# A change to a kernel

A Trainium2 kernel in Tile for eight cores. Each change is traced through the code before it is run; then its result is given, and at the end why.

## The inputs

From the reference program:

~~~python
kernel_name = 'mk_prb_d1_jaxref_r4_faa65b'
~~~

The reference program's inputs, by name, type and shape, before any split over the cores:

~~~text
L0_attn_x: bfloat16 [16, 512, 256]
L0_attn_Wq: bfloat16 [512, 256]
L0_attn_Wkv_down: bfloat16 [64, 256]
L0_attn_Wk_up: bfloat16 [512, 64]
L0_attn_Wv_up: bfloat16 [512, 64]
L0_attn_Wo: bfloat16 [256, 512]
L0_ffn_w_gate: bfloat16 [704, 256]
L0_ffn_w_up: bfloat16 [704, 256]
L0_ffn_w_down: bfloat16 [256, 704]
~~~

## The kernel

This version passes the check below.

~~~python
import concourse.bass as bass
from concourse import mybir
from concourse.kernels.custom_comms.mesh import tile_mesh_allgather_device
from concourse.libnrt import PhysicalAddress, get_dma_mask_from_physical, logical_to_physical_core_id
F32 = mybir.dt.float32
F16 = mybir.dt.float16
BF = mybir.dt.bfloat16
I32 = mybir.dt.int32
U16 = mybir.dt.uint16
A = mybir.AluOpType
AF = mybir.ActivationFunctionType
X = mybir.AxisListType.X
ALL = ("core_a", "core_b", "hbm")
GROUPS = [list(range(8))]
NT = 8
NH = 16
P1 = 3
ET = mybir.EngineType
MANUAL = {ET.SP}
STARTUP = {ET.PE, ET.DVE, ET.Activation}
MIDDLE = {ET.SP}
POST = {ET.SP}
NORM_ON_ACT = range(8)
def input_shard_spec():
    return {
        "L0_attn_x": (ALL, None, None),
        "L0_ffn_w_gate": (("core_a", "core_b"), "hbm"),
        "L0_ffn_w_up": (("core_a", "core_b"), "hbm"),
        "L0_ffn_w_down": (ALL, None),
    }
def gather_on_rank0(tc, cc, recv, out, mine):
    for arm in tc.SwitchCoreId([mybir.EngineType.Pool]):
        me = arm.logical % 8
        phys = [logical_to_physical_core_id(arm.logical - me + r, arm.node_id_4, trn_type="TRN2") for r in range(8)]
        masks = [get_dma_mask_from_physical(p, phys[0]) for p in phys]
        to = PhysicalAddress.from_phys(phys[0])
        cc.remote_dma(out[:, me], mine, remote_sem=recv, pid=to.pnc, routing_id=to.rid, dma_engine_mask=masks[me])
        if me == 0:
            cc.wait_inc(recv, sum(m.bit_count() for m in masks), acquire=[out])
def v16(ap):
    return ap.rearrange("p (b j) -> p b j", j=16)
def ajb(ap):
    return ap.rearrange("p (a j b) -> p a j b", a=4, j=16)
def bc(ap):
    return ap.rearrange("p (a b) -> p a b", a=4)[:, :, None, :].to_broadcast([128, 4, 16, 11])
MAGIC = 1.5 * 2.0**22
S14 = 2.0**14
def fp4_round(nc, y):
    yu = y.bitcast(U16)
    nc.vector.tensor_scalar(yu, yu, 255, None, A.add)
    nc.vector.tensor_scalar(yu, yu, 0xFE00, None, A.bitwise_and)
def fp4_exponent(nc, y, e):
    nc.vector.tensor_scalar(e.bitcast(I32), y.bitcast(I32), 0x7F800000, None, A.bitwise_and)
    nc.vector.tensor_scalar(e, e, 1.0, MAGIC, A.max, A.mult)
def fp4_grid(nc, y, e, y3, out, scale_bc):
    nc.gpsimd.tensor_tensor(y, y, e, A.add)
    nc.gpsimd.tensor_tensor(y, y, e, A.subtract)
    return nc.gpsimd.tensor_tensor(out, y3, scale_bc, A.mult)
def kernel(tc, ins, outs):
    nc = tc.nc
    out = outs[0]
    x = ins["L0_attn_x"]
    with (
        tc.sbuf_pool(name="const", bufs=1) as cp,
        tc.sbuf_pool(name="work", bufs=2) as wp,
        tc.sbuf_pool(name="pexp", bufs=3) as ep,
        tc.psum_pool(name="psA", bufs=2) as pA,
        tc.psum_pool(name="psB", bufs=3) as pB,
        tc.psum_pool(name="psC", bufs=3) as pC,
        tc.manual_schedule(engines=MANUAL),
    ):
        due, clock = [], [0]
        def later(n, f, *a):
            due.append((clock[0] + n, f, a))
        def tick():
            now = [d for d in due if d[0] <= clock[0]]
            due[:] = [d for d in due if d[0] > clock[0]]
            for _, f, a in now:
                f(*a)
            clock[0] += 1
        warm = cp.tile([128, 512], BF, name="warm")
        nc.vector.memset(warm[:], 0.0)
        neg = cp.tile([1, 512], F16, name="neg")
        nc.vector.memset(neg[:], -1.0)
        LT = [cp.tile([128, 1024], F16, name=f"LT{i}") for i in range(2)]
        QA = [cp.tile([128, 8, 512], F16, name=f"QA{i}") for i in range(2)]
        LR = [slice(0, 64), slice(64, 128)]
        ZR = [slice(64, 128), slice(0, 64)]
        OR = [slice(64, 65), slice(0, 1)]
        wz = warm[:].bitcast(F16)
        for i, eng in enumerate((nc.vector, nc.gpsimd)):
            eng.memset(LT[i][ZR[i], :], 0.0)
            eng.memset(QA[i][ZR[i], 0:1, :], 0.0)
        def neg_rows():
            for i in range(2):
                nc.sync.dma_start(
                    out=LT[i][OR[i], :].rearrange("p (a n) -> p a n", a=2),
                    in_=neg[:, None, :].to_broadcast([1, 2, 512]),
                )
        def zero_qa(g, n):
            for i in range(2):
                nc.sync.dma_start(out=QA[i][ZR[i], g : g + n, :], in_=wz[ZR[i], None, :].to_broadcast([64, n, 512]))
        xb = cp.tile([128, NT, 256], BF, name="xb")
        xf = x[:, :, :].rearrange("b (t p) d -> p (b t) d", p=128)
        nc.sync.dma_start(out=xb[:, 0:2, :], in_=xf[:, 0:2, :])
        nc.scalar.dma_start(out=xb[:, 2:4, :], in_=xf[:, 2:4, :])
        wkv = cp.tile([64, 256], BF, name="wkv")
        nc.scalar.dma_start(out=wkv[:], in_=ins["L0_attn_Wkv_down"][:, :])
        wk = cp.tile([128, 4, 64], BF, name="wk")
        nc.scalar.dma_start(out=wk[:], in_=ins["L0_attn_Wk_up"][:, :].rearrange("(k p) m -> p k m", p=128))
        wq = cp.tile([128, 4, 256], BF, name="wq")
        nc.scalar.dma_start(out=wq[:], in_=ins["L0_attn_Wq"][:, :].rearrange("(k p) m -> p k m", p=128))
        for i in range(2, 4):
            nc.sync.dma_start(out=xb[:, 2 * i : 2 * i + 2, :], in_=xf[:, 2 * i : 2 * i + 2, :])
        wgu = cp.tile([88, 4, 128], BF, name="wgu")
        nc.sync.dma_start(out=wgu[:, 0:2, :], in_=ins["L0_ffn_w_gate"][:, :].rearrange("(h p) c -> p h c", p=88))
        nc.sync.dma_start(out=wgu[:, 2:4, :], in_=ins["L0_ffn_w_up"][:, :].rearrange("(h p) c -> p h c", p=88))
        wd = cp.tile([32, 704], BF, name="wd")
        nc.sync.dma_start(out=wd[:], in_=ins["L0_ffn_w_down"][:, :])
        neg_rows()
        zero_qa(1, 3)
        wv = cp.tile([128, 4, 64], BF, name="wv")
        nc.sync.dma_start(out=wv[:], in_=ins["L0_attn_Wv_up"][:, :].rearrange("(k p) m -> p k m", p=128))
        wo = cp.tile([128, 2, 512], BF, name="wo")
        nc.sync.dma_start(out=wo[:], in_=ins["L0_attn_Wo"][:, :].rearrange("(k p) m -> p k m", p=128))
        zero_qa(4, 4)
        mhalf = cp.tile([128, 4], F32, name="mhalf")
        nc.vector.memset(mhalf[:], -0.5)
        idf = cp.tile([128, 128], F32, name="idf")
        nc.gpsimd.memset(idf[:], 0.0)
        nc.gpsimd.affine_select(
            out=idf[:], in_=idf[:], compare_op=A.not_equal, fill=1.0, base=0,
            pattern=[[-1, 128]], channel_multiplier=1,
        )
        idh = cp.tile([128, 128], F16, name="idh")
        idb = cp.tile([128, 128], BF, name="idb")
        dummy = cp.tile([128, 4], F32, name="dummy")
        nc.scalar.activation(dummy[:], mhalf[:], AF.Exp)
        Ln = cp.tile([128, NT, 65], F16, name="Ln")
        nc.gpsimd.memset(Ln[:, :, 64:65], 1.0)
        def warm_up(n):
            for _ in range(n):
                pwm = pB.tile([128, 512], F32, name="pwm", tag="B")
                nc.tensor.matmul(pwm[:], warm[:, 0:128], warm[:], start=True, stop=True)
        st = cp.tile([128, NT, 6], F32, name="st")
        mv = cp.tile([128, NT, 2], F32, name="mv")
        rstd = cp.tile([128, NT], F32, name="rstd")
        nmean = cp.tile([128, NT], F32, name="nmean")
        xn = cp.tile([128, NT, 256], F16, name="xn")
        xn32 = cp.tile([128, NT, 256], F32, name="xn32")
        xnT = cp.tile([128, 2, 1024], F16, name="xnT")
        def ln_stats(t0):
            for t in range(t0, t0 + 4):
                nc.vector.bn_stats(st[:, t, :], xb[:, t, :])
                if t > t0:
                    nc.vector.bn_aggr(mv[:, t - 1, :], st[:, t - 1, :])
            nc.vector.bn_aggr(mv[:, t0 + 3, :], st[:, t0 + 3, :])
        def ln_rstd(hb):
            sl = slice(4 * hb, 4 * hb + 4)
            nc.vector.tensor_scalar(rstd[:, sl], mv[:, sl, 1], 1e-5, None, A.add)
            nc.gpsimd.tensor_tensor(rstd[:, sl], rstd[:, sl], mhalf[:], A.pow)
        def ln_xn(t):
            if t >= 4:
                nc.scalar.activation(
                    xn[:, t, :], xb[:, t, :], AF.Identity, bias=nmean[:, t : t + 1], scale=rstd[:, t : t + 1]
                )
                return
            nc.vector.tensor_scalar(xn[:, t, :], xb[:, t, :], mv[:, t, 0:1], rstd[:, t : t + 1], A.subtract, A.mult)
        def ln_nmean(hb):
            sl = slice(4 * hb, 4 * hb + 4)
            nc.vector.scalar_tensor_tensor(nmean[:, sl], mv[:, sl, 0], -1.0, rstd[:, sl], A.mult, A.mult)
        def xn_transpose(hb):
            ts = range(4 * hb, 4 * hb + 4)
            for k in range(2):
                pt = pC.tile([128, 4, 128], F16, name="pt", tag="C")
                for t in ts:
                    nc.tensor.transpose(pt[:, t - 4 * hb, :], xn[:, t, k * 128 : k * 128 + 128], idh[:])
                nc.scalar.copy(xnT[:, k, hb * 512 : hb * 512 + 512], pt[:].rearrange("p a b -> p (a b)"))
        wkvT = cp.tile([128, 2, 128], F16, name="wkvT")
        Mw = cp.tile([128, 2, 4, 128], F16, name="Mw")
        def weights_qk():
            pw = pC.tile([128, 2, 64], BF, name="pw", tag="C")
            for k in range(2):
                nc.tensor.transpose(pw[:, k, :], wkv[:, k * 128 : k * 128 + 128], idb[0:64, 0:64])
            nc.scalar.copy(wkvT[:, :, 0:64], pw[:])
            nc.scalar.copy(wkvT[:, :, 64:128], pw[:])
            for par in range(2):
                pm = pA.tile([128, 2, 4, 64], F32, name="pm", tag="A")
                for mt in range(2):
                    for pr in range(4):
                        nc.tensor.matmul(
                            pm[:, mt, pr, :],
                            wq[64 * par : 64 * par + 64, pr, mt * 128 : mt * 128 + 128],
                            wk[64 * par : 64 * par + 64, pr, :],
                            start=True, stop=True,
                        )
                nc.scalar.mul(Mw[:, :, :, 64 * par : 64 * par + 64], pm[:], 0.125)
        def latents(b):
            tk = slice(b * 512, b * 512 + 512)
            pl = pC.tile([128, 512], F32, name="pl", tag="C")
            for k in range(2):
                nc.tensor.matmul(pl[:], wkvT[:, k, :], xnT[:, k, tk], start=(k == 0), stop=(k == 1))
            nc.vector.tensor_copy(LT[0][0:64, tk], pl[0:64, :])
            return lambda: nc.scalar.copy(LT[1][64:128, tk], pl[64:128, :])
        def latents_n(b):
            pn = pC.tile([128, 4, 64], F32, name="pn", tag="C")
            for t in range(4):
                for k in range(2):
                    nc.tensor.matmul(
                        pn[:, t, :], xnT[:, k, (4 * b + t) * 128 : (4 * b + t + 1) * 128], wkvT[:, k, 0:64],
                        start=(k == 0), stop=(k == 1),
                    )
            nc.scalar.copy(Ln[:, 4 * b : 4 * b + 4, 0:64], pn[:])
        def queries(g, between=None):
            b, pr = divmod(g, 4)
            pq = pC.tile([128, 512], F32, name="pq", tag="C")
            for k in range(2):
                nc.tensor.matmul(
                    pq[:], Mw[:, k, pr, :], xnT[:, k, b * 512 : b * 512 + 512], start=(k == 0), stop=(k == 1)
                )
            nc.scalar.copy(QA[0][0:64, g, :], pq[0:64, :])
            if between:
                between()
            nc.scalar.copy(QA[1][64:128, g, :], pq[64:128, :])
        wguq = cp.tile([88, 4, 128], F16, name="wguq")
        wdq = cp.tile([32, 704], F16, name="wdq")
        wsend = cp.tile([128, 544], F16, name="wsend")
        wall = cp.tile([128, 8, 544], F16, name="wall")
        nc.gpsimd.memset(wsend[64:128, 512:544], 0.0)
        wspec = {
            "gu": (88, 32, wgu[:].rearrange("p a b -> p (a b)")),
            "d": (32, 44, wd[:]),
        }
        wst = {}
        for tag, (P, NB, _) in wspec.items():
            F = NB * 16
            wst[tag] = [
                cp.tile([P, n], d, name=f"w{i}_{tag}") for i, (n, d) in enumerate(((NB, F32), (NB, F32), (F, F16)))
            ]
        def wq_scale(tag):
            P, NB, w = wspec[tag]
            nc.vector.tensor_reduce(wst[tag][0][:], v16(w), X, A.max, apply_absolute_value=True)
        def wq_inv(tag):
            P, NB, w = wspec[tag]
            am, iv, y = wst[tag]
            nc.vector.tensor_scalar(am[:], am[:], S14 / 6.0, 1e-12 * S14, A.mult, A.max)
            nc.vector.reciprocal(iv[:], am[:])
            nc.gpsimd.tensor_tensor(v16(y[:]), v16(w), iv[:, :, None].to_broadcast([P, NB, 16]), A.mult)
        def wq_round(tag):
            am, _, y = wst[tag]
            fp4_round(nc, y[:])
            if tag == "gu":
                nc.gpsimd.tensor_tensor(
                    v16(wguq[:].rearrange("p a b -> p (a b)")), v16(y[:]),
                    am[:, :, None].to_broadcast([88, 32, 16]), A.mult,
                )
            else:
                nc.vector.tensor_tensor(
                    wdq[:].rearrange("p (a j b) -> p a b j", a=4, j=16),
                    y[:].rearrange("p (a b j) -> p a b j", a=4, j=16),
                    am[:].rearrange("p (a b) -> p a b", a=4)[:, :, :, None].to_broadcast([32, 4, 11, 16]), A.mult,
                )
        def send_gu():
            pg = pC.tile([128, 4, 88], F16, name="pg", tag="C")
            for i in range(4):
                nc.tensor.transpose(pg[:, i, :], wguq[:, i, :], idh[0:88, 0:88])
            nc.vector.tensor_copy(
                wsend[:, 0:352].rearrange("p (m j b) -> p m j b", m=2, j=16),
                pg[:].rearrange("p a b -> p (a b)").rearrange("p (m b j) -> p m j b", m=2, j=16),
            )
        def send_d():
            pd = pC.tile([128, 6, 32], F16, name="pd", tag="C")
            for c in range(6):
                n = 128 if c < 5 else 64
                nc.tensor.transpose(pd[0:n, c, :], wdq[:, c * 128 : c * 128 + n], idh[0:32, 0:32])
            ds = wsend[:, 352:544].rearrange("p (c o) -> p c o", c=6)
            nc.vector.tensor_copy(ds[:, 0:5, :], pd[:, 0:5, :])
            nc.vector.tensor_copy(ds[0:64, 5, :], pd[0:64, 5, :])
            later(1, send_all)
        def send_all():
            tile_mesh_allgather_device(tc, wall[:], wsend[:], "R p f -> S p R f", replica_groups=GROUPS)
        wak = wall[:].rearrange("p (a k) n -> p a k n", k=2)
        def w_up(m, k, hf):
            return wak[:, 2 * hf : 2 * hf + 2, k, 176 * m : 176 * m + 176]
        def w_down(c):
            return wall[:, :, 352 + 32 * c : 384 + 32 * c]
        woT = cp.tile([128, 4, 256], BF, name="woT")
        BT = cp.tile([128, 4, 256], F16, name="BT")
        def weights_vo(step):
            if step == 0:
                pwo = pC.tile([128, 4, 256], BF, name="pwo", tag="C")
                for dt_ in range(4):
                    for ot in range(2):
                        nc.tensor.transpose(
                            pwo[:, dt_, ot * 128 : ot * 128 + 128], wo[:, ot, dt_ * 128 : dt_ * 128 + 128], idb[:]
                        )
                nc.scalar.copy(woT[:], pwo[:])
                return
            half = step - 1
            pb = pC.tile([128, 2, 256], F32, name="pb", tag="C")
            for par in range(2):
                ps = slice(64 * par, 64 * par + 64)
                for i in range(2):
                    pr = 2 * half + i
                    nc.tensor.matmul(pb[ps, i, :], wv[ps, pr, :], woT[ps, pr, :], start=True, stop=True)
            nc.scalar.copy(BT[:, 2 * half : 2 * half + 2, :], pb[:])
        xq = cp.tile([128, NT, 256], F16, name="xq")
        xqT = cp.tile([128, 2, 1024], F16, name="xqT")
        def normal_x(t2):
            for t in (t2, t2 + 1):
                nc.scalar.activation(
                    xn32[:, t, :], xb[:, t, :], AF.Identity, bias=nmean[:, t : t + 1], scale=rstd[:, t : t + 1]
                )
        quant_ops = {}
        fl = "p t (b j) -> p (t b) j"
        def quant_x(t2):
            d3 = xn32[:, t2 : t2 + 2, :].rearrange(fl, j=16)
            am = wp.tile([128, 32], F32, name="am_x", bufs=4)
            nc.vector.tensor_reduce(am[:], d3, X, A.max, apply_absolute_value=True)
            later(1, quant_x1, t2, d3, am)
        def quant_x1(t2, d3, am):
            nc.vector.tensor_scalar(am[:], am[:], 1.0 / 6.0, 1e-12, A.mult, A.max)
            later(1, quant_x2, t2, d3, am)
        def quant_x2(t2, d3, am):
            iv = wp.tile([128, 32], F32, name="iv_x", bufs=4)
            nc.vector.reciprocal(iv[:], am[:])
            y = wp.tile([128, 512], F32, name="y_x", bufs=3)
            nc.gpsimd.tensor_tensor(v16(y[:]), d3, iv[:, :, None].to_broadcast([128, 32, 16]), A.mult)
            later(3, quant_x3, t2, am, y)
        def quant_x3(t2, am, y):
            e = wp.tile([128, 512], F32, name="e_x")
            fp4_exponent(nc, y[:], e[:])
            quant_ops[t2] = fp4_grid(
                nc, y[:], e[:], v16(y[:]), xq[:, t2 : t2 + 2, :].rearrange(fl, j=16),
                am[:, :, None].to_broadcast([128, 32, 16]),
            )
            later(5, xq_transpose, t2)
        def xq_transpose(t2):
            px = pC.tile([128, 2, 2, 128], F16, name="px", tag="C")
            for i in range(2):
                for k in range(2):
                    nc.tensor.transpose(px[:, k, i, :], xq[:, t2 + i, k * 128 : k * 128 + 128], idh[:])
            nc.scalar.copy(xqT[:, :, t2 * 128 : t2 * 128 + 256], px[:].rearrange("p k t c -> p k (t c)"))
        On = cp.tile([128, NT, 512], F16, name="On")
        OT = cp.tile([128, 4, 1024], F16, name="OT")
        mcs, PTs, pos_ = {}, {}, {}
        def head(h):
            g, par = divmod(h, 2)
            return g, par, g // 4, g % 4
        def s_max(h, qt):
            g, par, b, pr = head(h)
            if par == 0 and qt == 0:
                mcs[g] = wp.tile([128, 2, 4], F16, name="mc", bufs=3)
            ps = pB.tile([128, 512], F32, name="ps", tag="B")
            nc.tensor.matmul(
                ps[:], QA[par][:, g, qt:512:4], LT[par][:, b * 512 : b * 512 + 512], start=True, stop=True
            )
            return g, par, qt, ps
        def s_max_reduce(g, par, qt, ps):
            nc.vector.tensor_reduce(mcs[g][:, par, qt : qt + 1], ps[:], X, A.max)
            if qt == 3:
                nc.sync.dma_start(out=QA[par][OR[par], g, :], in_=mcs[g][:, par, :])
        def scores(h, kt):
            g, par, b, pr = head(h)
            if kt == 0:
                PTs[h] = ep.tile([128, 4, 512], F16, name="PT")
            sT = pA.tile([128, 512], F32, name="sT", tag="A")
            ks = slice((4 * b + kt) * 128, (4 * b + kt) * 128 + 128)
            nc.tensor.matmul(sT[:], LT[par][:, ks], QA[par][:, g, :], start=True, stop=True)
            nc.scalar.activation(PTs[h][:, kt, :], sT[:], AF.Exp)
        def av(h, qt):
            g, par, b, pr = head(h)
            if qt == 0:
                pos_[h] = pC.tile([128, 4, 65], F32, name="po", tag="C")
            for kt in range(4):
                nc.tensor.matmul(
                    pos_[h][:, qt, :], PTs[h][:, kt, qt * 128 : qt * 128 + 128], Ln[:, 4 * b + kt, :],
                    start=(kt == 0), stop=(kt == 3),
                )
            if qt == 3:
                rl = wp.tile([128, 4], F32, name="rl", bufs=4)
                nc.vector.reciprocal(rl[:], pos_[h][:, :, 64])
                later(1, norm, h, rl)
        def norm(h, rl):
            g, par, b, pr = head(h)
            po = pos_[h]
            hh = 2 * pr + par
            if h in NORM_ON_ACT:
                for q in range(4):
                    nc.scalar.mul(On[:, 4 * b + q, hh * 64 : hh * 64 + 64], po[:, q, 0:64], rl[:, q : q + 1])
            else:
                nc.vector.tensor_tensor(
                    On[:, 4 * b : 4 * b + 4, hh * 64 : hh * 64 + 64], po[:, :, 0:64],
                    rl[:, :, None].to_broadcast([128, 4, 64]), A.mult,
                )
            if h % 2 == 1:
                later(2, o_transpose, h // 2)
        def o_transpose(g):
            b, pr = divmod(g, 4)
            pot = pC.tile([128, 4, 128], F16, name="pot", tag="C")
            for qt in range(4):
                nc.tensor.transpose(pot[:, qt, :], On[:, 4 * b + qt, pr * 128 : pr * 128 + 128], idh[:])
            nc.scalar.copy(OT[:, pr, b * 512 : b * 512 + 512], pot[:].rearrange("p a b -> p (a b)"))
        def scores2(s, i):
            qh, h = s // 4, 12 + s % 4
            g, par, b, pr = head(h)
            if i == 0:
                PTs[NH + s] = ep.tile([128, 4, 256], F16, name="PT2")
            pool, tag = (pA, "A") if s < 2 or i == 0 else (pB, "B")
            sT = pool.tile([128, 2, 256], F32, name="sT2", tag=tag)
            for k in range(2):
                ks = slice((4 + 2 * i + k) * 128, (4 + 2 * i + k) * 128 + 128)
                nc.tensor.matmul(
                    sT[:, k, :], LT[par][:, ks], QA[par][:, g, 256 * qh : 256 * qh + 256], start=True, stop=True
                )
            nc.scalar.activation(PTs[NH + s][:, 2 * i : 2 * i + 2, :], sT[:], AF.Exp)
        def av2(s, i):
            if i == 0:
                pos_[NH + s] = pC.tile([128, 2, 65], F32, name="po2", tag="C")
            po = pos_[NH + s]
            for kt in range(4):
                nc.tensor.matmul(
                    po[:, i, :], PTs[NH + s][:, kt, i * 128 : i * 128 + 128], Ln[:, 4 + kt, :],
                    start=(kt == 0), stop=(kt == 3),
                )
            if i == 1:
                rl = wp.tile([128, 2], F32, name="rl2", bufs=4)
                nc.vector.reciprocal(rl[:], po[:, :, 64])
                norm2(s, rl)
        def norm2(s, rl):
            qh, hh_ = s // 4, 4 + s % 4
            po = pos_[NH + s]
            t0 = 4 + 2 * qh
            if s < 0:
                for q in range(2):
                    nc.scalar.mul(On[:, t0 + q, hh_ * 64 : hh_ * 64 + 64], po[:, q, 0:64], rl[:, q : q + 1])
            else:
                nc.vector.tensor_tensor(
                    On[:, t0 : t0 + 2, hh_ * 64 : hh_ * 64 + 64], po[:, :, 0:64],
                    rl[:, :, None].to_broadcast([128, 2, 64]), A.mult,
                )
            if s % 2 == 1:
                later(1, o_transpose2, 2 + s % 4 // 2, qh)
        def o_transpose2(pr, qh):
            t0 = 4 + 2 * qh
            pot = pC.tile([128, 2, 128], F16, name="pot2", tag="C")
            for q in range(2):
                nc.tensor.transpose(pot[:, q, :], On[:, t0 + q, pr * 128 : pr * 128 + 128], idh[:])
            nc.scalar.copy(OT[:, pr, t0 * 128 : t0 * 128 + 256], pot[:].rearrange("p a b -> p (a b)"))
            if pr == 3:
                later(1, attn_out, 4, range(4))
                later(1, attn_out, 5, range(4))
                later(1, send_out, 2)
        def scores3(u):
            t, h = 6 + u // 4, 12 + u % 4
            g, par, b, pr = head(h)
            PTs[NH + 8 + u] = ep.tile([128, 4, 128], F16, name="PT3")
            sT = pA.tile([128, 4, 128], F32, name="sT3", tag="A")
            for kt in range(4):
                nc.tensor.matmul(
                    sT[:, kt, :], LT[par][:, (4 + kt) * 128 : (5 + kt) * 128],
                    QA[par][:, g, (t - 4) * 128 : (t - 3) * 128], start=True, stop=True,
                )
            nc.scalar.activation(PTs[NH + 8 + u][:], sT[:], AF.Exp)
            later(2, av3, u)
        def av3(u):
            po = pC.tile([128, 65], F32, name="po3", tag="C")
            for kt in range(4):
                nc.tensor.matmul(
                    po[:], PTs[NH + 8 + u][:, kt, :], Ln[:, 4 + kt, :], start=(kt == 0), stop=(kt == 3)
                )
            rl = wp.tile([128, 1], F32, name="rl3", bufs=4)
            nc.vector.reciprocal(rl[:], po[:, 64:65])
            t, hh_ = 6 + u // 4, 4 + u % 4
            nc.vector.tensor_scalar(On[:, t, hh_ * 64 : hh_ * 64 + 64], po[:, 0:64], rl[:], None, A.mult)
            if u % 2 == 1:
                later(1, o_transpose3, 2 + u % 4 // 2, t)
        def o_transpose3(pr, t):
            pot = pC.tile([128, 128], F16, name="pot3", tag="C")
            nc.tensor.transpose(pot[:], On[:, t, pr * 128 : pr * 128 + 128], idh[:])
            nc.scalar.copy(OT[:, pr, t * 128 : t * 128 + 128], pot[:])
            later(1, attn_out, t, range(pr, pr + 1))
            if pr == 3:
                later(1, send_out, t - 3)
        hh = cp.tile([128, NT, 704], F16, name="hh")
        mine = cp.tile([128, NT, 256], BF, name="mine")
        acc = cp.tile([128, 4, 256], F32, name="acc")
        hqT_s = {}
        hq_s = [cp.tile([128, 768], BF, name=f"hq{i}") for i in range(3)]
        for i in range(3):
            nc.gpsimd.memset(hq_s[i][:, 704:768], 0.0)
        def ffn_up(t, hf):
            pgu = []
            for m, pool, tag in ((0, pC, "C"), (1, pA, "A")):
                p2 = pool.tile([128, 2, 176], F32, name="p2" + tag, tag=tag)
                for k in range(2):
                    nc.tensor.matmul(
                        p2[:], xqT[:, k, t * 128 : t * 128 + 128], w_up(m, k, hf), start=(k == 0), stop=(k == 1)
                    )
                pgu.append(p2)
            sg = wp.tile([128, 2, 176], F32, name="sg", bufs=3)
            nc.scalar.activation(sg[:], pgu[0][:], AF.Silu)
            later(1, ffn_h, t, hf, sg, pgu)
        def ffn_h(t, hf, sg, pgu):
            nc.vector.scalar_tensor_tensor(
                hh[:, t, 352 * hf : 352 * hf + 352].rearrange("p (a n) -> p a n", a=2),
                sg[:], 2.0**-7, pgu[1][:], A.mult, A.mult,
            )
        def ffn_quant(t):
            hm = wp.tile([128, 44], F32, name="hm", bufs=5)
            nc.vector.tensor_reduce(
                hm[:], hh[:, t, :].rearrange("p (a j b) -> p a b j", a=4, j=16), X, A.max, apply_absolute_value=True
            )
            later(1, ffn_quant1, t, hm)
        def ffn_quant1(t, hm):
            nc.vector.tensor_scalar(hm[:], hm[:], 2.0**21 / 6.0, 1e-12 * 2.0**14, A.mult, A.max)
            hi = wp.tile([128, 44], F32, name="hi", bufs=4)
            nc.vector.reciprocal(hi[:], hm[:])
            later(1, ffn_quant2, t, hm, hi)
        def ffn_quant2(t, hm, hi):
            hi16 = wp.tile([128, 44], F16, name="hi16", bufs=4)
            nc.vector.tensor_scalar(hi16[:], hi[:], 128.0, 60000.0, A.mult, A.min)
            yh = wp.tile([128, 704], F16, name="yh", bufs=3)
            nc.gpsimd.tensor_tensor(ajb(yh[:]), ajb(hh[:, t, :]), bc(hi16[:]), A.mult)
            later(2, ffn_quant3, t, hm, yh)
        def ffn_quant3(t, hm, yh):
            fp4_round(nc, yh[:])
            nc.gpsimd.tensor_tensor(ajb(hq_s[t % 3][:, 0:704]), ajb(yh[:]), bc(hm[:]), A.mult)
        def hq_transpose(t):
            pht = pC.tile([128, 6, 128], BF, name="pht", tag="C")
            for c in range(6):
                nc.tensor.transpose(pht[:, c, :], hq_s[t % 3][:, c * 128 : c * 128 + 128], idb[:])
            hqT = wp.tile([128, 6, 128], BF, name="hqT", bufs=4)
            nc.scalar.copy(hqT[:], pht[:])
            hqT_s[t] = hqT
        def ffn_down(t, prs):
            hqT = hqT_s.pop(t)
            pf = pC.tile([128, 256], F32, name="pf", tag="C")
            nc.tensor.matmul(pf[:], idb[:], xb[:, t, :], start=True, stop=False)
            for pr in prs:
                nc.tensor.matmul(pf[:], OT[:, pr, t * 128 : t * 128 + 128], BT[:, pr, :], start=False, stop=False)
            pf3 = pf[:].rearrange("p (r o) -> p r o", r=8)
            for c in range(6):
                nc.tensor.matmul(pf3, hqT[:, c, :], w_down(c), start=False, stop=(c == 5))
            if len(prs) == 4:
                nc.scalar.copy(mine[:, t, :], pf[:])
            else:
                nc.scalar.copy(acc[:, t - 4, :], pf[:])
        pf2s = {}
        def attn_out(t, prs):
            if prs[0] == 0:
                pf2s[t] = pB.tile([128, 256], F32, name="pf2", tag="B")
            pf = pf2s[t]
            for pr in prs:
                nc.tensor.matmul(
                    pf[:], OT[:, pr, t * 128 : t * 128 + 128], BT[:, pr, :], start=(pr == 0), stop=(pr == 3)
                )
            if prs[-1] == 3:
                nc.vector.tensor_tensor(mine[:, t, :], pf[:], acc[:, t - 4, :], A.add)
        of = out[:, :, :].rearrange("(r b) (t p) d -> p r b t d", r=8, p=128)
        CH = ((0, 2), (2, 2), (4, 2), (6, 1), (7, 1))
        evs = {t0: cp.tile([128, 8, n, 256], BF, name=f"every{t0}") for t0, n in CH}
        def clear_out():
            with tc.issue_after(quant_ops[6].ins):
                for e in evs.values():
                    nc.gpsimd.memset(e[:].bitcast(F32), 0.0)
        def send_out(i):
            t0, n = CH[i]
            gather_on_rank0(tc, cc, cc.sems[i], evs[t0][:], mine[:, t0 : t0 + n, :])
            if t0 < 6:
                later(6 if t0 < 4 else 3, store_out, i)
            else:
                store_out(i)
        def store_out(i):
            t0, n = CH[i]
            for t in range(n):
                nc.sync.dma_start(out=of[:, :, t0 // 4, t0 % 4 + t, :], in_=evs[t0][:, :, t, :])
        maxes = [(h, qt) for h in range(NH) for qt in range(4)]
        pend = []
        def next_max(n=1):
            for _ in range(n):
                if maxes:
                    pend.append(s_max(*maxes.pop(0)))
        def reduce_max(n=2):
            for _ in range(n):
                if pend:
                    s_max_reduce(*pend.pop(0))
        region = tc.manual_schedule(engines=STARTUP)
        region.__enter__()
        warm_up(9)
        nc.vector.tensor_copy(idb[:], idf[:])
        nc.vector.tensor_copy(idh[:], idf[:])
        weights_qk()
        warm_up(3)
        ln_stats(0)
        ln_rstd(0)
        wq_scale("gu")
        for t in range(4):
            ln_xn(t)
        xn_transpose(0)
        ln_nmean(0)
        wq_scale("d")
        lt1 = latents(0)
        queries(0, lt1)
        wq_inv("gu")
        next_max(3)
        wq_inv("d")
        normal_x(0)
        reduce_max(1)
        wq_round("gu")
        queries(1)
        next_max(1)
        latents_n(0)
        reduce_max(1)
        next_max(1)
        quant_x(0)
        reduce_max(1)
        next_max(1)
        tick()
        reduce_max(1)
        next_max(1)
        ln_stats(4)
        ln_rstd(1)
        normal_x(2)
        tick()
        region.__exit__(None, None, None)
        region = tc.manual_schedule(engines=MIDDLE)
        region.__enter__()
        later(0, queries, 2)
        later(0, wq_round, "d")
        later(2, ln_nmean, 1)
        later(4, queries, 3)
        later(1, send_gu)
        later(2, send_d)
        for t in range(4, 8):
            later(5 + (t - 4) // 2, ln_xn, t)
        later(8, xn_transpose, 1)
        later(10, lambda: latents(1)())
        later(14, latents_n, 1)
        later(18, queries, 4)
        for n in range(1, 4):
            if n > 1:
                later((0, 0, 3, 6)[n], normal_x, 2 * n)
            later((2, 1, 4, 7)[n], quant_x, 2 * n)
        for h in range(P1):
            for i in range(4):
                scores(h, i)
                reduce_max()
                if i == 3:
                    for qt in range(4):
                        later(2 + qt, av, h, qt)
                tick()
                next_max()
        later(4, clear_out)
        for t in range(NT):
            for hf in range(2):
                ffn_up(t, hf)
                reduce_max()
                tick()
                if (2 * t + hf) % 2 == 0:
                    next_max()
        for n in range(1, 4):
            later((0, 1, 6, 11)[n], queries, 4 + n)
        for n in range(3):
            later((14, 16, 18)[n], weights_vo, n)
        region.__exit__(None, None, None)
        region = tc.manual_schedule(engines=POST)
        region.__enter__()
        with tc.collective(replica_groups=GROUPS, shared_outs=[e[:] for e in evs.values()], sems=len(CH)) as cc:
            for i in range(NT):
                t = (i + 4) % 8
                q = 4 * i + 2
                later(q, ffn_quant, t)
                later(q + 8, hq_transpose, t)
                d = q + 11
                later(d, ffn_down, t, range(4 if t < 4 else 0))
                if t in (1, 3):
                    later(d + 1, send_out, t // 2)
            n0 = 4 * (8 - P1)
            later(n0 + 26, attn_out, 6, range(2))
            later(n0 + 27, attn_out, 7, range(2))
            for h in range(P1, 12):
                for i in range(4):
                    scores(h, i)
                    reduce_max()
                    if i == 3:
                        for qt in range(4):
                            later(2 + qt, av, h, qt)
                    tick()
                    next_max()
            for s in range(4):
                for i in range(2):
                    scores2(s, i)
                    reduce_max()
                    if i == 1:
                        for q in range(2):
                            later(2 + q, av2, s, q)
                    tick()
                    next_max()
            for u in range(8):
                scores3(u)
                reduce_max()
                tick()
                next_max()
            while due:
                tick()
        region.__exit__(None, None, None)
~~~

## The check

Each version is built for the chip and then run in the instruction-level simulator with its race detector on. The run must end, and the outputs must be finite and agree with the reference within bounds. A version can fail by a data race, a semaphore race, a deadlock, NaN or inf, wrong values, a read of memory that it has not written, or a refusal by the build. The simulator fills memory that was never written with NaN and refuses most reads of bytes that still belong to an earlier tile. Tile gives a tile its slot at its first write; tiles of one tag take their slots in the order in which the code first writes them, while other ready work may be reordered; a deadlock over slots is found when the kernel is built.

## Change 1, to the kernel above

~~~diff
--- before.py
+++ after.py
@@ -14,7 +14,7 @@
 GROUPS = [list(range(8))]
 NT = 8
 NH = 16
-P1 = 3
+P1 = 2
 ET = mybir.EngineType
 MANUAL = {ET.SP}
 STARTUP = {ET.PE, ET.DVE, ET.Activation}
@@ -597,15 +597,16 @@
         wq_scale("gu")
         for t in range(4):
             ln_xn(t)
+        ln_nmean(0)
         xn_transpose(0)
-        ln_nmean(0)
+        normal_x(0)
         wq_scale("d")
         lt1 = latents(0)
         queries(0, lt1)
         wq_inv("gu")
         next_max(3)
+        quant_x(0)
         wq_inv("d")
-        normal_x(0)
         reduce_max(1)
         wq_round("gu")
         queries(1)
@@ -613,7 +614,6 @@
         latents_n(0)
         reduce_max(1)
         next_max(1)
-        quant_x(0)
         reduce_max(1)
         next_max(1)
         tick()
@@ -651,7 +651,7 @@
                         later(2 + qt, av, h, qt)
                 tick()
                 next_max()
-        later(4, clear_out)
+        later(8, clear_out)
         for t in range(NT):
             for hf in range(2):
                 ffn_up(t, hf)
@@ -669,7 +669,7 @@
         with tc.collective(replica_groups=GROUPS, shared_outs=[e[:] for e in evs.values()], sems=len(CH)) as cc:
             for i in range(NT):
                 t = (i + 4) % 8
-                q = 4 * i + 2
+                q = 4 * i + (2 if i < 4 else 7)
                 later(q, ffn_quant, t)
                 later(q + 8, hq_transpose, t)
                 d = q + 11
~~~

### Trace

1. The diff, hunk by hunk.
 - `P1 = 3` becomes 2: trip counts of the MIDDLE and POST score loops, and `n0`.
 - `ln_nmean(0)`, `normal_x(0)` and `quant_x(0)` move earlier in STARTUP: `nmean`, `xn32`, `am_x`.
 - The old `quant_x(0)` call goes.
 - `later(4, clear_out)` becomes 8: the `evs` memsets.
 - `q` gains 5 for i ≥ 4: `hm`, `yh`, `hq_s`, `hqT`, `pf`, and the `send_out` for chunks 0 and 1.

2. Moved STARTUP calls: does each find its inputs? `ln_nmean(0)` reads `mv` and `rstd`, written by `ln_stats(0)` and `ln_rstd(0)` above it. `normal_x(0)` reads `nmean[:, 0:2]` after that, and `quant_x(0)` reduces `xn32[:, 0:2, :]` after `normal_x(0)`. All are written earlier under the same names. The ACT operands (an SBUF source and two [128,1] pointers) are legal.

3. The clock. `later(n, ...)` stores `clock[0] + n`; `tick()` runs entries with due ≤ clock, then increments. There is no tick between the old and new positions of `quant_x(0)`, so both run at clock 0 and give `quant_x1` due 1. The first STARTUP tick (clock 0) runs nothing; the second (clock 1) runs `quant_x1`, setting `quant_x2` due 2. STARTUP ends at clock 2.

4. The chain for t2 = 0 in MIDDLE. Clock 2 runs `quant_x2`, with `later(3, quant_x3, ...)` due 5. Clock 5 runs `quant_x3`, with `later(5, xq_transpose, t2)` due 10. So `xq_transpose(0)` is emitted inside the tick at clock 10. The earlier call bought no clock step.

5. When does `ffn_up(0, 0)` come? `for h in range(P1): for i in range(4):` now makes 8 ticks, at clocks 2 to 9, leaving clock 10. The next loop calls `ffn_up(t, hf)` and only then `reduce_max()` and `tick()`. Therefore `ffn_up(0, 0)` is emitted at clock 10, before that clock's tick emits `xq_transpose(0)`. With P1 = 3 the loop used clocks 2 to 13 and `ffn_up(0, 0)` followed at 14, four ticks after the transpose.

6. Is there another writer of `xqT`? It is allocated as `cp.tile([128, 2, 1024], F16, name="xqT")`, with no memset or DMA. The only write is `nc.scalar.copy(xqT[:, :, t2 * 128 : t2 * 128 + 256], ...)` in `xq_transpose`. Could another call have come first? t2 = 2: `quant_x` due 3, then 4, 5, 8, transpose 13. t2 = 4: 6, 7, 8, 11, 16. t2 = 6: 9, 10, 11, 14, 19. None precedes clock 10. So the matmul `xqT[:, k, t * 128 : t * 128 + 128]` with t = 0 reads columns 0 to 127 of a tile with no write before it in the code. Dependencies follow emitted order, so the later copy becomes a writer after this reader and cannot supply it.

7. Other `ffn_up` trips. t = 2 is emitted at clock 14, transpose at 13. t = 4 is at 18, transpose 16. t = 6 is at 22, transpose 19. These are covered. The weights come from `send_all` at clock 5 (`send_gu` 3, `send_d` 4), before clock 10. Only trip (0, 0) is short; (0, 1), at clock 11, finds its data.

8. `clear_out`: due 10 + 8 = 18, formerly 14 + 4 = 18. `quant_ops[6]` is set by `quant_x3(6)` at clock 14, so the key exists.

9. POST starts at clock 26 instead of 30. `n0` = 24 puts `attn_out(6)` at 26 + 24 + 26 = 76, as 30 + 20 + 26 did. `ffn_down(0)` falls at 26 + 23 + 11 = 60. Head 7 scores end at tick 49, its last `av` is at 54, `norm` 55 and `o_transpose(3)` 57, so `OT` precedes it. BT's last `weights_vo` is at 44. For `hq_s[1]`, t = 4 is transposed at relative clock 10 and t = 7 writes it at 18. These close.

10. Weighing: the single fault is certain on every schedule, since it is in the order of the emitted code. The first FFN matmul takes its stationary operand from `xqT` bytes nobody has written, on a tile whose slot comes only with its first write. NaN could follow downstream, but the unwritten read itself is met first. The forecast is a failure by a read of never-written memory.

Verdict before the run: it reads memory that it has not written, or goes out of bounds (chance of passing: 3 in 100).

### Result

The version read memory that it had not written, or went out of bounds.

~~~text
concourse.bass_interp.WorkerFailure: Worker process crashed during simulation: 1 (exit code 1), 2 (exit code 1), 3 (exit code 1), 5 (exit code 1), 6 (exit code 1), 8 (exit code 1)
Worker 1 raised RuntimeError: Attempt to read data for sbuf tensor xqT_188 (id: 48) accessed memory that's uninitialized
(The other workers' errors are in this exception's `raised`, and on stderr.)
~~~

## Trying a fix

Steps 5 and 6 found this fault: the `xqT_188` of the message is `xqT`, read by `ffn_up(0, 0)` at clock 10 ahead of `xq_transpose(0)`. The repair must put that transpose one tick earlier; shortening only its delay keeps `P1 = 2` and the other three timings.

~~~diff
--- before.py
+++ after.py
@@ -335,5 +335,5 @@
                 am[:, :, None].to_broadcast([128, 32, 16]),
             )
-            later(5, xq_transpose, t2)
+            later(4 if t2 == 0 else 5, xq_transpose, t2)
         def xq_transpose(t2):
             px = pC.tile([128, 2, 2, 128], F16, name="px", tag="C")
~~~

`quant_x3(0)` runs at clock 5, so the transpose and its copy come in the tick at clock 9, before `ffn_up(0, 0)`. The new risk is the order of tag C: `px` now comes while `po` of head 0 is open, before `av(0, 3)`. Its copy frees it at once, so two of three slots are in use. The later pairs still precede their readers, and the POST clocks close. A hidden second fault is the remaining doubt. Chance of passing: 88 in 100.

The patched version passed the check.

The pass confirms that with the transpose for t2 = 0 one tick earlier the read of `xqT` finds its data, and that tag C builds with `px` there; the patched version was not run on a chip. The patch cures the fault and keeps the change whole, giving up one tick between `quant_x3(0)` and its transpose. The try's "must" was too strong: emitting `ffn_up` after that clock's `tick()` would also put the write first in the code, though that was not run. The moved STARTUP calls were not tested alone.

## Why change 1 failed

The rule is that of traced order: Tile draws dependencies between accesses as the code emits them, so a write emitted after a read cannot feed it. In the passing kernel `P1 = 3` kept four ticks between the two, and nothing else guarded them.

A chip would be harmed too (not run): the matmul would take whatever bytes the tile held, and those values feed `hh` and the output.

The trace in hindsight. The forecast was right, by the true cause. Steps 5 and 6 decided it, and they hold. A recount confirms the failing version's transposes at 10, 13, 16 and 19 and the first FFN reads of each pair at 10, 14, 18 and 22.

The patched version's pass settles, for the simulator, the doubts closed in steps 8 and 9 on `clear_out`, `OT`, `BT` and `hq_s`, since those lines stayed. No step rested on left-out lines.

To carry over. When a loop that advances a deferred-call clock is shortened, or a deferred call is given a longer delay, recompute the due clock of each deferred producer and compare it with the clock at which its first direct reader is emitted, noting whether that reader stands before or after the tick.
